# Moving one pair of down-weight magnitude sums into the first batch's slot routine

A Trainium2 kernel in Tile, reviewed for correctness before it was run.

## The reference

~~~python
import numpy as np
import jax
import jax.numpy as jnp
def _softmax(x, axis=-1):
    return jax.nn.softmax(x, axis=axis)
def _gelu(x):
    return jax.nn.gelu(x, approximate=True)
def _silu(x):
    return jax.nn.silu(x)
def _sigmoid(x):
    return jax.nn.sigmoid(x)
def _layernorm(x, axis=-1, eps=1e-05):
    m = jnp.mean(x, axis=axis, keepdims=True)
    v = jnp.var(x, axis=axis, keepdims=True)
    return (x - m) / jnp.sqrt(v + eps)
def _scatter_add(tgt, idx, src, axis=0):
    return tgt.at[idx].add(src)
def _segment_sum(src, seg, n):
    return jax.ops.segment_sum(src, seg, n)
kernel_name = 'mk_cond_seq_d1_seqx_r2_8b4419'
def setup_inputs(seed: int=0):
    np.random.seed(seed)
    _w = jnp.asarray
    def _rec_inputs():
        import jax
        import jax.numpy as jnp
        _rk = jax.random.key(seed)
        x = -0.0003929 + 0.9999 * jax.random.normal(jax.random.fold_in(_rk, 1), (4, 1024, 512), jnp.float32)
        _lenS = 1024 - jax.random.randint(jax.random.fold_in(_rk, 7), (4,), 0, max(1, 1024 // 4) + 1, jnp.int32)
        _lenS2 = 1024 - jax.random.randint(jax.random.fold_in(_rk, 8), (4,), 0, max(1, 1024 // 4) + 1, jnp.int32)
        cond_256 = -0.0209273 + 1.04763 * jax.random.normal(jax.random.fold_in(_rk, 11), (4, 128), jnp.float32)
        return (x, cond_256)
    x, cond_256 = _rec_inputs()
    def _L0_cond_setup():
        import jax, jax.numpy as jnp
        import numpy as np
        EPS = 1e-06
        def act_quant(x):
            scale = 127.0 / jnp.clip(jnp.max(jnp.abs(x), axis=-1, keepdims=True), 1e-05, None)
            return jnp.clip(jnp.round(x * scale), -128.0, 127.0) / scale
        def weight_quant(w):
            scale = 1.0 / jnp.clip(jnp.mean(jnp.abs(w)), 1e-05, None)
            return jnp.clip(jnp.round(w * scale), -1.0, 1.0) / scale
        key = jax.random.key(seed)
        k0, k1, k2, k3, k4 = jax.random.split(key, 5)
        B, S, D, FF, C = (4, 2048, 512, 2048, 128)
        return {'x': jax.random.normal(k0, (B, S, D), jnp.float32), 'cond': jax.random.normal(k1, (B, C), jnp.float32), 'norm_w': jax.random.normal(k2, (D, C), jnp.float32) * 0.02, 'up_w': jax.random.normal(k3, (2 * FF, D), jnp.float32) * 0.02, 'down_w': jax.random.normal(k4, (D, FF), jnp.float32) * 0.02}
    _L0_cond_all = _L0_cond_setup()
    _L0_cond_in = {k: v for k, v in _L0_cond_all.items() if k in ('norm_w', 'up_w', 'down_w')}
    del _L0_cond_all
    return {'x': x, 'cond_256': cond_256, 'L0_cond_norm_w': _L0_cond_in['norm_w'], 'L0_cond_up_w': _L0_cond_in['up_w'], 'L0_cond_down_w': _L0_cond_in['down_w']}
def reference(x, cond_256, L0_cond_norm_w, L0_cond_up_w, L0_cond_down_w):
    import jax
    import jax.numpy as jnp
    def _L0_cond_ref(x, cond, norm_w, up_w, down_w):
        import jax, jax.numpy as jnp
        import numpy as np
        EPS = 1e-06
        def act_quant(x):
            scale = 127.0 / jnp.clip(jnp.max(jnp.abs(x), axis=-1, keepdims=True), 1e-05, None)
            return jnp.clip(jnp.round(x * scale), -128.0, 127.0) / scale
        def weight_quant(w):
            scale = 1.0 / jnp.clip(jnp.mean(jnp.abs(w)), 1e-05, None)
            return jnp.clip(jnp.round(w * scale), -1.0, 1.0) / scale
        scale = cond @ norm_w.T + 1.0
        ms = jnp.mean(x * x, axis=-1, keepdims=True)
        h = x * (scale[:, None, :] * jax.lax.rsqrt(ms + EPS))
        u = h @ up_w.T
        val, gate = jnp.split(u, 2, axis=-1)
        h = val * jax.nn.gelu(gate, approximate=False)
        hq = h + jax.lax.stop_gradient(act_quant(h) - h)
        wq = down_w + jax.lax.stop_gradient(weight_quant(down_w) - down_w)
        y = hq @ wq.T
        return y + x
    x = _L0_cond_ref(x, cond_256, L0_cond_norm_w, L0_cond_up_w, L0_cond_down_w)
    return x
_drawn_inputs = setup_inputs
def setup_inputs(seed=0):
    import zlib
    import numpy as np
    out = dict(_drawn_inputs(seed))
    spreads = {}
    factors = {}
    for name, (base, spread) in spreads.items():
        noise = np.random.default_rng([zlib.crc32(name.encode()), seed]).standard_normal(out[name].shape)
        drawn = base * np.exp(spread * noise) if base else spread * noise
        out[name] = jnp.asarray(drawn.astype(out[name].dtype))
    for name, factor in factors.items():
        out[name] = (out[name] * factor).astype(out[name].dtype)
    return out
~~~

## The kernel before

This version passed the check below.

Parts that the change does not touch are left out, as marked.

~~~python
from contextlib import ExitStack
from itertools import islice, zip_longest
import concourse.bass as bass
import concourse.tile as tile
from concourse import bass_isa, mybir
from concourse.masks import make_identity
from concourse._compat import with_exitstack
F32 = mybir.dt.float32
F16 = mybir.dt.float16
BF16 = mybir.dt.bfloat16
F8 = mybir.dt.float8e4
I32 = mybir.dt.int32
AF = mybir.ActivationFunctionType
ALU = mybir.AluOpType
AX = mybir.AxisListType
PSUM = bass.MemoryType.PSUM
P = 128
EXPONENT = 0x7F800000
MAGIC = 1.5 * 2.0**23
EPS = 1e-6
W_UP = 2.0**12
X_UP = 2.0**8
C_ALL = 7
PLACE = {4: 0, 5: 1, 6: 2, 2: 3, 3: 4, 0: 5, 1: 6}
Y_FROM, Y_TO = 3, 5
W_AT = {
# ... lines 27 to 39 left out
):
    nc = tc.nc
    PE, ACT, DVE, POOL, SP = nc.tensor, nc.scalar, nc.vector, nc.gpsimd, nc.sync
    B, S, D = x.shape
    C = cond.shape[1]
    FF = down_w.shape[1]
    TOK = 512
    HALF = D // 2
    NA = TOK // P
    NK = D // P
    NJ = FF // P
# ... lines 51 to 53 left out
    cpool = ctx.enter_context(tc.tile_pool(name="const", bufs=1))
    sm = ctx.enter_context(tc.tile_pool(name="small", bufs=2))
    wpool = ctx.enter_context(tc.tile_pool(name="work", bufs=2))
    psum = ctx.enter_context(tc.tile_pool(name="psum", bufs=2, space=PSUM))
    ident = cpool.tile([P, P], F32, name="ident")
    neghalf = cpool.tile([P, 4], F32, name="neghalf")
    DVE.memset(neghalf, -0.5)
    emask = cpool.tile([P, 2], I32, name="emask")
    DVE.memset(emask, EXPONENT)
    undo = cpool.tile([P, 4], F32, name="undo")
# ... lines 64 to 66 left out
    unmagic = cpool.tile([P, 1], F32, name="unmagic")
    DVE.memset(unmagic, -MAGIC)
    one = cpool.tile([P, 1], F32, name="one")
    DVE.memset(one, 1.0)
    ones = one.to_broadcast([P, P])
    R = cpool.tile([P, 2, NA * 2048], F32, name="R")
    M_AT = NA * C_ALL * HALF
    NSLOT = NJ + 2
    H = cpool.tile([P, NSLOT, 2, TOK], F32, name="H")
    wd = cpool.tile([P, 2, 4, NJ // 2, P], BF16, name="wd")
    wd8 = wd.bitcast(F8).rearrange("p c k j (o y) -> p c k j o y", y=2)
    SXY = cpool.tile([P, 2, 7, 2, HALF], F16, name="SXY")
# ... lines 79 to 100 left out
    XP = R[:, 0, 0:4096].bitcast(F16)
    XP = XP.rearrange("p (l k t) -> p l k t", l=2, k=NK)
# ... lines 103 to 106 left out
    FAST = NJ - 2
# ... lines 108 to 120 left out
    def bank(tag, bufs, shape=None, name=None):
        return psum.tile(shape or [P, TOK], F32, name=name or tag, tag=tag, bufs=bufs)
    def po_bank(name, shape=None):
        return bank("po", 3, shape, name)
    scT = cpool.tile([P, NK, B], F32, name="scT")
    dx = cpool.tile([P, B], F32, name="dx")
    ux = cpool.tile([P, B], F32, name="ux")
# ... lines 128 to 160 left out
    def cond_largest(b0, b1):
# ... lines 162 to 164 left out
        mx = sm.tile([P, B], F32, name=f"mx_{b0}", tag="mx")[:, : b1 - b0]
# ... lines 166 to 173 left out
    def cond_range_steps(pm, b0, b1):
        n = b1 - b0
        dg = sm.tile([B, B], F32, name=f"dg_{b0}", tag="dg")[:n, :n]
        yield dg
        d4 = sm.tile([B, 1], F32, name=f"d4_{b0}", tag="d4")[:n]
# ... lines 179 to 200 left out
    def cond_rows():
        pr = po_bank("pr", [NK * B, P])
        PE.transpose(pr, scT.rearrange("p k b -> p (k b)"), ident)
        rows = sm.tile([NK * B, P], F32, name="rows", bufs=1)
        DVE.tensor_copy(rows, pr)
        SP.dma_start(out=rows_dram, in_=rows)
    def cond_load_scale(b):
        sc = wpool.tile([P, D], F32, name=f"sc_{b}", tag="sc", bufs=1)
# ... lines 209 to 215 left out
    sw = cpool.tile([P, NJ, 2], F32, name="sw")
    sg0 = sm.tile([P, NJ, 2], F32, name="sg_0", tag="sg")
    up_v = up_w.rearrange("(t j p) d -> j p t d", t=2, p=P)
    W_SLOT = {1: 12, 2: 13, 0: 14}
    W_EARLY = {3: 11, 4: 6, 5: 7, 6: 9, 7: 10, 8: 11}
    ROW_SLOT = {2: 16, 3: 8, 4: 15, 5: 16}
# ... lines 222 to 232 left out
    BY_SUM = 3
    def row_place(j):
        return H[:, ROW_SLOT.get(j, 15 + j % 2)]
    def w_largest(j, t0=0, t1=2):
        t = slice(t0, t1)
        am = sm.tile([P, 2], F32, name=f"wam_{j}_{t0}", tag="wam")[:, t]
# ... lines 239 to 245 left out
    def w_factor_steps(j, am, t0=0, t1=2):
# ... lines 247 to 253 left out
        if j not in iv:
            iv[j] = sm.tile([P, 2], F32, name=f"iv_{j}", tag="iv", bufs=3)
# ... lines 256 to 269 left out
    ROWS = 2
    LATE = 6
# ... lines 272 to 326 left out
    def s_parts(j):
        if j >= FAST:
            if j not in s_rows:
                s_rows[j] = [
                    wpool.tile([P, 2, 2, HALF], F16, name=f"s_rows_{j}_{n}", tag="xr") for n in range(2)
# ... lines 332 to 380 left out
    wmean = cpool.tile([P, 1], F32, name="wmean")
    wsc = cpool.tile([P, 1], F32, name="wsc")
    wsum = cpool.tile([P, 2 * NK], F32, name="wsum")
    HF = FF // 2
    ND = 2 * NK
# ... lines 386 to 392 left out
    def d_sum(n):
        jk = wpool.tile([P, HF], BF16, name=f"djk_{n}", tag="gm", bufs=1)
        ACT.activation(jk, d_part(n), AF.Abs, accum_out=wsum[:, n : n + 1])
    def d_total():
        part = sm.tile([P, 1], F32, name="wpart", bufs=1)
# ... lines 398 to 406 left out
    def d_fetch(n):
        if n == 2:
            v = H[:, NJ].rearrange("p h t -> p (h t)")
        else:
            tag = ("xn", "xt", None, "nx", "xn", "xt", "nx", "xn")[n]
            v = wpool.tile([P, HF], F32, name=f"dn_{n}", tag=tag, bufs=1)
# ... lines 413 to 417 left out
    def d_sign(n):
        y = n % 2
        if y == 0:
            tn[n // 2] = wpool.tile([P, HF], BF16, name=f"tn_{n}", tag="xr")
# ... lines 422 to 428 left out
    D_SUMS = [("T1", "B12", "B11"), ("T2", "B22", "T1"), ("T3", "B22", "B12"), ("T4", "B21", "T2")]
# ... lines 430 to 436 left out
    class Tokens:
        def __init__(self, b, a, at=None, nx_at=None):
            self.b, self.a = b, a
            if at is None:
                if b == 1 and a % 2:
                    v = wpool.tile([P, 2 * TOK], F32, name=f"xa_{b}_{a}", tag="am", bufs=1)
                    self.xn = v.rearrange("p (h d) -> p h d", h=2)
                else:
                    self.xn = wpool.tile([P, 2, D], F32, name=f"xn_{b}_{a}", tag="xn", bufs=1)
                self.xt = wpool.tile([P, 4, HALF], F32, name=f"xt_{b}_{a}", tag="xt", bufs=1)
# ... lines 447 to 453 left out
        def norm(self):
            b, a = self.b, self.a
            jk = self.xt.rearrange("p (h n) d -> p h (n d)", h=2)
            ssq = sm.tile([P, 2], F32, name=f"ssq_{b}_{a}", tag="ssq")
            self.rs = sm.tile([P, 2], F32, name=f"rs_{b}_{a}", tag="rs")
# ... lines 459 to 489 left out
        def high(self):
            if self.nx_at is None:
                self.nx = wpool.tile(
# ... lines 493 to 509 left out
    TERMS = [(w, 1 - w, k) for w in (1, 0) for k in range(2)] + [(0, 0, k) for k in range(2)]
    FIRST = {0: (0, 0), 1: (2, 0), 2: (2, 1)}
# ... lines 512 to 542 left out
    TMP = [H[:, 5], H[:, 14], H[:, 4], H[:, 12], H[:, 8]]
# ... lines 544 to 553 left out
    def gains(b):
        sg[b] = sm.tile([P, NJ, 2], F32, name=f"sg_{b}", tag="sg")
# ... lines 556 to 562 left out
    WHOLE = 6
    def plain_half(j, h, between=nothing):
# ... lines 565 to 568 left out
        t1 = wpool.tile([P, TOK], F32, name=f"g_{j}_{h}", tag="t1")
# ... lines 570 to 574 left out
    def plain_first(between):
# ... lines 576 to 590 left out
        t1 = wpool.tile([P, TOK], F32, name="g_0_0", tag="t1")
# ... lines 592 to 596 left out
    ):
        up = g < B * NJ
        prev = live.pop(g - 1, None)
        def first_value():
            product(5, g, cur["A"], False, True)
            cur["t2"] = wpool.tile([P, TOK], F32, name=f"t2_{g}", tag="t2")
            ACT.copy(cur["t2"], cur["A"])
        if up:
# ... lines 605 to 612 left out
            cur["v"] = wpool.tile([P, TOK], F32, name=f"v_{g}", tag="v")
# ... lines 614 to 617 left out
            cur["t1"] = wpool.tile([P, TOK], F32, name=f"t1_{g}", tag="t1")
# ... lines 619 to 645 left out
    def pair_max(b, i, h):
# ... lines 647 to 651 left out
        def largest():
            gm.append(wpool.tile([P, TOK], F32, name=f"gm_{b}_{i}_{h}", tag="gm", bufs=1))
            DVE.tensor_reduce(gm[0], v, AX.X, ALU.max, apply_absolute_value=True)
        return [largest, lambda: DVE.tensor_tensor(m, m, gm[0], ALU.max)]
    ready = sm.tile([P, 1], F32, name="ready", bufs=1)
# ... lines 657 to 659 left out
    def am_tile(b):
        return wpool.tile([P, 2 * TOK], F32, name=f"am_{b}", tag="am", bufs=1)
# ... lines 662 to 674 left out
    FOLD = 16
    def token_row(h, am):
        few = sm.tile([P, TOK // FOLD], F32, name=f"few_{h}", tag="few")[:FOLD]
# ... lines 678 to 680 left out
    def token_fold(h, few):
        row = wpool.tile([P, TOK], F32, name=f"row_{h}", tag="gm", bufs=1)[0:1]
# ... lines 683 to 721 left out
    def down_load(b, h, a):
        xr = wpool.tile([P, D], F32, name=f"xr_{b}_{h}_{a}", tag="xr")
# ... lines 724 to 797 left out
            xr = self.xrs[h][:, c]
            DVE.scalar_tensor_tensor(xr, v, self.dq[:, n : n + 1], xr, ALU.mult, ALU.add)
    ctx.enter_context(tc.manual_schedule())
    start_t = sm.tile([P, 1], F32, name="start_t", bufs=1)
    eps = sm.tile([P, 1], F32, name="eps", bufs=1)
    DVE.memset(eps, EPS)
    ACT.dma_start(out=cn, in_=cond)
    SP.dma_start(out=nw, in_=norm_w.rearrange("(k p) c -> p k c", p=P))
    ACT.activation(start_t, one, AF.Sqrt)
    X0 = H[:, 4:8].rearrange("p s h d -> p (s h) d")
    def first_load(n, m=1):
        SP.dma_start(
            out=X0[:, n : n + m],
            in_=xf[n * P : (n + m) * P, :].rearrange("(s p) d -> p s d", p=P),
        )
    ssq0 = sm.tile([P, 8], F32, name="ssq0", bufs=1)
    rs0 = sm.tile([P, 8], F32, name="rs0", bufs=1)
    def first_sum(n, eng=ACT):
        v, j, a = X0[:, n], junk[:, n % 4], ssq0[:, n : n + 1]
        if eng is ACT:
            ACT.activation(j, v, AF.Square, accum_out=a)
        else:
            eng.scalar_tensor_tensor(j, v, 1.0, v, ALU.mult, ALU.mult, accum_out=a)
    def rsqrt_root(n, m):
        z = sm.tile([P, m], F32, name=f"newton_{n}", bufs=1)
        ACT.activation(z, ssq0[:, n : n + m], AF.Sqrt, scale=1.0 / D, bias=eps)
        return z
    def rsqrt_steps(n, m, z):
        t, y = ssq0[:, n : n + m], rs0[:, n : n + m]
        ms = sm.tile([P, m], F32, name=f"mean_sq_{n}", bufs=1)
        DVE.reciprocal(y, z)
        yield
        DVE.tensor_scalar(ms, t, 1.0 / D, EPS, ALU.mult, ALU.add)
        yield
        DVE.tensor_tensor(z, y, y, ALU.mult)
        yield
        DVE.scalar_tensor_tensor(z, z, -0.5, ms, ALU.mult, ALU.mult)
        yield
        DVE.scalar_tensor_tensor(y, z, 1.5, y, ALU.add, ALU.mult)
    def first_scale(n, eng):
        r = rs0[:, n : n + 1]
        if eng is ACT:
            ACT.activation(X0[:, n], X0[:, n], AF.Copy, scale=r)
        else:
            eng.tensor_scalar(X0[:, n], X0[:, n], r, 1.0, ALU.mult, ALU.mult)
    def first_turn(n, pts):
        for k in range(NK):
            c = (n % NA) * P
            PE.transpose(pts[k][:, c : c + P], X0[:, n, k * P : (k + 1) * P], ident)
    def first_high(h, k, pt):
        c = slice(h * TOK, (h + 1) * TOK)
        ACT.activation(XP[:, 0, k, c], pt, AF.Copy, scale=scT[:, k, 0:1])
    def first_low(h, k, pt, eng=DVE):
        c = slice(h * TOK, (h + 1) * TOK)
        eng.scalar_tensor_tensor(
            XP[:, 1, k, c], pt, scT[:, k, 0:1], XP[:, 0, k, c], ALU.mult, ALU.subtract
        )
    def keep_warm(n):
        pz = bank("A", 2, name="pz")
        for i in range(n):
            PE.matmul(pz, warm[:, :P], warm, start=True, stop=True)
    first_load(0, 2)
    first_load(2, 2)
    w_load(0)
    first_load(4, 2)
    first_load(6, 2)
    w_load(1)
    w_load(2)
    keep_warm(3)
    pc = cond_first_row()
    cond_turn()
    keep_warm(5)
    cond_scale(0, pc)
    mx = cond_largest(0, 1)
    pm = cond_over(mx, 0, 1, "A")
    first_sum(0)
    first_sum(1, DVE)
    root = rsqrt_root(0, 2)
    cond_scale_rest()
    keep_warm(4)
    steps = cond_range_steps(pm, 0, 1)
    dg = next(steps)
    next(steps)
    next(steps)
    in_turn(rsqrt_steps(0, 2, root), steps)
    pd = cond_spread(dg, 0, 1, "A")
    keep_warm(7)
    first_sum(2)
    first_sum(3, DVE)
    am = w_largest(0, 1, 2)
    root = rsqrt_root(2, 2)
    factor = w_factor_steps(0, am, 1, 2)
    in_turn(rsqrt_steps(2, 2, root), islice(factor, 2))
    first_scale(0, ACT)
    first_scale(1, ACT)
    in_turn(factor)
    first_scale(3, DVE)
    first_scale(2, ACT)
    w_scale(0, (1,))
    cond_undo(pd, 0, 1)
    ptx = [po_bank(f"ptx_0_{k}") for k in range(3)] + [bank("A", 2, name="ptx_0_3")]
    for n in (0, 1, 3, 2):
        first_turn(n, ptx)
    w_turn(0, [bank("E", 2, name=f"pw_0_{t}") for t in (1, 0)], (1,))
    w_range(0, 0, 1)
    first_high(0, 0, ptx[0])
    w_high(0, (1,))
    w_scale(0, (0,))
    first_sum(4, DVE)
    w_low(0, (1,))
    w_gain(0)
    first_high(0, 1, ptx[1])
    first_high(0, 2, ptx[2])
    first_high(0, 3, ptx[3])
    first_sum(5)
    w_range(1)
    w_gain(1)
    w_scale(1, (0,))
    first_low(0, 0, ptx[0])
    def second_part():
        w_turn(0, ts=(0,))
        w_high(0, (0,))
        w_low(0, (0,))
        w_scale(1, (1,))
        first_sum(6)
        first_sum(7)
        first_low(0, 1, ptx[1])
        first_low(0, 2, ptx[2])
        rsqrt(ssq0[:, 4:8], rs0[:, 4:8], DVE)
        first_low(0, 3, ptx[3])
        ACT.activation(start_t, neghalf[:, 0:1], AF.Gelu)
    D_SUM = {0: (4, 5), 1: (6, 7), 2: (2, 3), 3: (0, 1)}
    D_LATE = [
        ((0, "x"), d_round, 2), ((0, "x"), d_sign, 2), ((0, "y"), d_round, 3),
        ((1, "x"), d_sign, 3), ((1, "x"), d_round, 4), ((1, "y"), d_sign, 4),
        ((2, "x"), d_round, 5), ((2, "x"), d_sign, 5), ((2, "y"), d_round, 6),
        ((3, "x"), d_sign, 6), ((3, "x"), d_round, 7), ((3, "y"), d_sign, 7),
    ]
    D_MOVES = {
        0: ((d_turn, 0),),
        1: ((d_turn, 1), (d_fetch, 6)),
        2: ((d_turn, 2), (d_fetch, 7)),
        4: ((d_turn, 3),),
    }
    T0_STEPS = {
        (1, 1): [
            lambda: t0_whole(0, 0, 0), lambda: t0_whole(1, 0, 1),
            lambda: t0_sum(2, 1, 0, ALU.subtract),
        ],
        (2, 0): [
            lambda: t0_whole(3, 2, 1), lambda: t0_sum(3, 3, 1, ALU.subtract),
            lambda: t0_sum(0, 3, 0, ALU.add),
        ],
        (2, 1): [lambda: t0_whole(1, 2, 0), lambda: t0_sum(4, 1, 0, ALU.subtract)],
        (3, 0): [
            lambda: t0_high(3, 3), lambda: t0_high(0, 2),
            lambda: t0_low(2, 1), lambda: t0_low(3, 3), lambda: t0_low(0, 2),
        ],
        (5, 1): [lambda: t0_high(4, 0), lambda: t0_low(4, 0)],
    }
    D_MEAN = 4
    TOKENS = {5: 0, 7: 1, 9: 2, 11: 3}
    LARGEST = {
        4: ((0, 0), (0, 1)), 5: ((1, 0), (1, 1)), 7: ((2, 0), (2, 1)), 9: ((3, 0), (3, 1)),
        13: ((4, 0), (4, 1)), 14: ((5, 0), (5, 1)), 15: ((6, 0), (6, 1)),
    }
    toks = {}
    def largest(j):
        for i, h in LARGEST.get(j, ()):
            for f in pair_max(0, i, h):
                f()
    def next_tokens(j):
        if j in TOKENS:
            toks[j] = toks[j + 1] = Tokens(1, TOKENS[j])
            toks[j].load()
    def t0_steps(j, h):
        for f in T0_STEPS.get((j, h), ()):
            f()
    def s_all(j):
        s_high(j)
        s_low(j, POOL)
        s_spill(j)
    def first_batch(j, sc):
        if j + 2 <= LATE:
            w_load(j + 4)
        if j >= 3:
            next_tokens(j + 2)
        t = toks.get(j)
        odd = t is not None and j not in TOKENS
        ahead = j + 2 >= FAST
        n = j + 2
        rows = LATE <= n < NJ
        if j + 1 < LATE:
            s_sums(j + 1)
        elif rows:
            s_sums(n, DVE if n >= FAST else POOL)
        if j + 3 < NJ:
            w_range(j + 3)
            w_gain(j + 3)
        plain_half(j, 0)
        if j == D_MEAN:
            part = d_total()
        largest(j)
        t0_steps(j, 1)
        if n < LATE:
            w_scale(n)
            w_rows(n)
        if j + 1 < LATE:
            s_all(j + 1)
        if j + 2 == FAST:
            s_high(FAST)
            s_low(FAST, POOL)
            s_turn(FAST)
        if j == 12:
            d_fetch(0)
        if t and not odd:
            t.norm()
        if t and not odd:
            t.scale(sc)
            if j < 11:
                t.sums()
        if j + 2 > LATE and j + 5 < NJ:
            w_load(j + 5)
        if odd:
            t.high()
            t.low(DVE)
        if odd and j + 2 < FAST:
            t.turn()
        plain_half(j, 1)
        t0_steps(j, 2)
        if j + 2 == FAST:
            s_spill(FAST)
        if j + 2 > FAST:
            s_high(j + 2)
            s_low(j + 2, POOL)
            s_turn(j + 2)
            d_fetch(1)
            s_spill(j + 2)
            toks[j - 1].turn()
        if j == 3:
            pd = cond_spread(dg, 1, B, "po")
            cond_undo(pd, 1, B)
            cond_rows()
        if j == D_MEAN:
            d_mean(part)
        own = rows and j + 1 >= LATE and not ahead
        rows = rows and not ahead
        def next_rows():
            if LATE <= j + 3 < NJ:
                w_scale(j + 3)
                w_rows(j + 3)
        if odd:
            next_rows()
        if own:
            s_high(n)
            s_low(n, POOL)
        if j == 11:
            t.sums()
        if not odd:
            next_rows()
        if own:
            s_spill(n)
        elif rows:
            s_sums(n)
            s_all(n)
            w_load(j + 5)
        for n in D_SUM.get(j, ()):
            d_sum(n)
        if j == NJ - 3:
            s_load_x(NJ)
            s_load_y(NJ)
            gains(1)
    def first_fast(j):
        last = j == NJ - 1
        def x():
            if last:
                d_round(1)
                d_sign(0)
            else:
                d_round(0)
        def y():
            if last:
                d_sign(1)
        def z():
            largest(j)
        slot(j, x, y, z)
        if last:
            s_load_x(j + 2)
            d_fetch(4)
            d_fetch(5)
        else:
            d_fetch(2)
            d_fetch(3)
    def second_slot():
        w_turn(1)
        w_high(1)
        first_scale(4, ACT)
        first_scale(5, DVE)
        w_low(1)
    def other_half():
        ptx = [po_bank(f"ptx_1_{k}") for k in range(3)] + [bank("A", 2, name="ptx_1_3")]
        for n in range(NA, 2 * NA):
            first_turn(n, ptx)
        for k in range(NK):
            first_high(1, k, ptx[k])
            first_low(1, k, ptx[k])
    plain_first({6: second_part, 16: second_slot})
    w_load(3)
    for n in range(4, ND):
        d_load(n)
    for n in (2, 3):
        d_load(n)
    first_scale(6, ACT)
    first_scale(7, DVE)
    w_range(2)
    w_gain(2)
    plain_half(1, 0, other_half)
    w_load(4)
    w_load(5)
    s_sums(0)
    w_scale(2)
    w_range(3)
    w_gain(3)
    w_rows(2)
    s_all(0)
    s_sums(1)
    plain_half(0, 1)
    w_scale(3)
    mx = cond_largest(1, B)
    w_rows(3)
    s_all(1)
    s_sums(2)
    t0_steps(1, 1)
    plain_half(1, 1)
    w_range(4)
    w_gain(4)
    t0_high(2, 1)
    w_scale(4)
    t0_steps(2, 0)
    for n in D_SUM[0]:
        d_sum(n)
    plain_half(2, 0)
    pm = cond_over(mx, 1, B, "po")
    w_load(6)
    for n in (0, 1):
        d_load(n)
    w_range(5)
    w_gain(5)
    dg = cond_range(pm, 1, B)
    w_rows(4)
    s_all(2)
    s_sums(3)
    t0_steps(2, 1)
    for n in D_SUM[1]:
        d_sum(n)
    plain_half(2, 1)
    t0_steps(3, 0)
    s_all(3)
    for n in D_SUM[2]:
        d_sum(n)
    for j in range(3, FAST):
        if j == 4:
            sc = cond_load_scale(1)
        if j == 5:
            cond_bring(1, sc)
        first_batch(j, sc if j >= 4 else None)
    for j in range(FAST, NJ):
        first_fast(j)
    PIECES = [
        (0, 0), (0, 1), (1, 0), (1, 1), (2, 0), (2, 1), (3, 1), (4, 1), (5, 1), (6, 1), (7, 1),
        (3, 0), (4, 0), (5, 0), (6, 0), (7, 0),
    ]
    BY_VECTOR = {(0, 0), (0, 1), (1, 0), (4, 0), (6, 0), (7, 0), (7, 1)}
    DOWN = {10: 0, 11: 1, 12: 2, 13: 3}
    SLOT_US = 9.07
    PAIR_US = 6.2 - 5.1
    D_SUM_AT = {(1, 9): ((0,), (2,)), (1, 10): ((1, 3), ())}
    D_SUM_US = 2.3
    OWN_US = 3.0
    class Filler:
        def __init__(self):
            self.items = []
        def add(self, slot, cost, f, due=None):
            self.items.append((slot, cost, f, due))
        def run(self, now, budget):
            n = 0
            while n < len(self.items):
                slot, cost, f, due = self.items[n]
                assert due is None or now <= due, (now, due)
                if slot > now or (cost > budget and due != now):
                    n += 1
                    if slot <= now:
                        break
                    continue
                del self.items[n]
                budget -= cost
                f(now)
            return budget
    AFTER = {"x": "y", "y": "z"}
    def after(now, n=1):
        j, p = now
        for _ in range(n):
            j, p = (j, AFTER[p]) if p in AFTER else (j + 1, "x")
        return j, p
    def add_pair(dve, act, b, i, h, at, then=None):
        steps = pair_max(b, i, h)
        for n, f in enumerate(steps):
            def go(now, f=f, last=n == len(steps) - 1):
                f()
                if last and then:
                    then(now)
            dve.add(at, 1.25 if n == 0 else 0.72, go)
    def add_pieces(dve, act, b, s, pieces, at):
        for i, h in pieces:
            slot = min(2 * i + 2, min(DOWN) - (2 if h else 1))
            def go(now, i=i, h=h, slot=slot):
                quant_scale(b, i, h, s)
                if (i, h) in BY_VECTOR:
                    quant_round(b, i, h)
                else:
                    act.add(after(now), 1.05, lambda now: quant_up(b, i, h), (slot, "y"))
                    act.add(after(now), 1.05, lambda now: quant_down(b, i, h), (slot, "y"))
            cost = 1.29 + (0.8 if (i, h) in BY_VECTOR else 0)
            dve.add(at, cost, go, (slot, "z" if (i, h) in BY_VECTOR else "x"))
    spare = []
    def old_places(a):
        if a == 0:
            v = wpool.tile([P, 2, D], F32, name="sq_0", tag="xn", bufs=1)
            u = wpool.tile([P, 4, HALF], F32, name="sr_0", tag="xt", bufs=1)
            u = u.rearrange("p n d -> p (n d)")
            spare.append(u[:, D:])
            return v[:, 0], v[:, 1], u[:, :D]
        if a == 1:
            v = wpool.tile([P, C_ALL, 2, HALF], F16, name="sq_1", tag="nx", bufs=1)
            v = v.rearrange("p c l d -> p (c l d)").bitcast(F32)
            return [v[:, n * D : (n + 1) * D] for n in range(3)]
        v = h_slots(B * NJ, 2).rearrange("p s h t -> p (s h) t")
        spare.append(v[:, 3])
        return [v[:, n] for n in range(3)]
    state = {}
    for b in range(1, B):
        dve, act = Filler(), Filler()
        if b > 1:
            gains(b)
        am = am_tile(b - 1)
        dq = state[b - 1] = sm.tile([P, 2 * NA], F32, name=f"dq_{b}", tag="dq")
        if b == 1:
            for at, f, n in D_LATE:
                act.add(at, 1.1, lambda now, f=f, n=n: f(n))
        last_pair = NJ // 2 - 1
        for h in range(2):
            add_pair(
                dve, act, b - 1, last_pair, h, (0, "xz"[h]),
                lambda now, h=h: token_max(b - 1, h, am),
            )
        for h in range(2):
            for cost, f in token_scale(h, am):
                dve.add((1, "x"), cost, lambda now, f=f: f())
        add_pieces(dve, act, b - 1, am, PIECES, (2, "x"))
        for i in range(NJ // 2 - 1):
            for h in range(2):
                add_pair(dve, act, b, i, h, (2 * i + 3, "x"))
        steps = {}
        pairs = {}
        if b + 1 < B:
            sc = cond_load_scale(b + 1)
            bring = lambda b=b, sc=sc: cond_bring(b + 1, sc)
            steps[1, "z"] = [(bring, (0.4, 0))]
            p0 = b * NJ + 12
            plan = [
                (None, p0, ((6, "z"), (7, "x"), (7, "y"), (9, "y"), (10, "x"), (10, "z"))),
                (p0 + 4, None, ((9, "y"), (10, "x"), (10, "y"), (11, "y"), (12, "x"), (12, "x"))),
                (None, None, ((10, "y"), (11, "x"), (11, "y"), (13, "x"), (13, "y"), (13, "z"))),
                (p0 + 2, p0 + 4, ((9, "z"), (12, "x"), (12, "y"), (14, "x"), (14, "y"), (14, "z"))),
            ]
            for a, (at, nx_at, places) in enumerate(plan):
                def make(a=a, at=at, nx_at=nx_at, b=b):
                    toks[a] = Tokens(b + 1, a, at, nx_at)
                    toks[a].load()
                fs = [
                    make,
                    lambda a=a: toks[a].norm(),
                    lambda a=a, sc=sc: toks[a].scale(sc),
                    lambda a=a: toks[a].high(),
                    lambda a=a: toks[a].low(DVE),
                    lambda a=a: toks[a].turn(),
                ]
                costs = ((0, 0), (0, 1.6), (0, 1.5), (0, 2.1), (2.6, 0), (0, 0))
                for place, f, c in zip(places, fs, costs):
                    steps.setdefault(place, []).append((f, c))
        for j in range(NJ):
            g = b * NJ + j
            down = b + 1 < B and j in DOWN
            if down:
                pair, a = pairs[j], DOWN[j]
                xrs = [down_load(b - 1, h, a) for h in range(2)]
            early_sums, late_sums = D_SUM_AT.get((b, j), ((), ()))
            left = SLOT_US + PAIR_US * down - OWN_US + 0.4
            more = D_SUM_US * len(late_sums) + 0.7 * (j + 1 == min(DOWN) and b + 1 < B)
            left -= D_SUM_US * len(early_sums) + more
            mine = {p: [sum(c[e] for _, c in steps.get((j, p), ())) for e in range(2)] for p in "xyz"}
            left -= sum(mine[p][0] for p in "xyz")
            act_left = {"x": 2.7, "y": 2.2 if down or b == 1 and j in (5, 6) else 1.1, "z": 0}
            def run(p):
                nonlocal left
                for f, _ in steps.get((j, p), ()):
                    f()
                if p == "x":
                    cap = min(left, 3.9 - mine["x"][0] - (0 if down else mine["y"][0] + more))
                    left -= cap - dve.run((j, p), cap)
                elif p == "z":
                    left = dve.run((j, p), left)
                if p != "z":
                    act.run((j, p), act_left[p] - mine[p][1])
            def early():
                if down:
                    pair.first([po_bank(f"po_{b}_{a}_{n}") for n in range(3)])
                    pair.sums(None, h_slots(g)[:, 0, 1])
                d_sums(early_sums)
            def next_pair():
                if b + 1 < B and j + 1 in DOWN:
                    pairs[j + 1] = Pair(b - 1, DOWN[j + 1])
                    pairs[j + 1].sum1(h_slots(g + 1)[:, 0, 0])
            def more_sums():
                next_pair()
                d_sums(late_sums)
            mid = [nothing] * 3
            if j + 1 == min(DOWN):
                mid[0] = more_sums
            if down:
                mid = [
                    lambda: (next_pair(), pair.third(xrs, dq), d_sums(late_sums)),
                    pair.fourth,
                    lambda: (loads(), pair.fifth()),
                ]
            def loads():
                if NJ + 2 <= g + 2 < B * NJ:
                    moves = D_MOVES.get(j, ()) if b == 1 else ()
                    s_load_x(
                        g + 2, [lambda f=f, n=n: f(n) for f, n in moves]
                    )
                if NJ + 1 <= g + 1 < B * NJ:
                    s_load_y(g + 1)
            if b + 1 == B and j in DOWN and DOWN[j] < 3:
                pairs[DOWN[j]] = Pair(b - 1, DOWN[j])
                places = old_places(DOWN[j])
                pairs[DOWN[j]].sum1(places[0])
                pairs[DOWN[j]].sums(*places[1:])
            if j == 4:
                token_turn(b - 1, am)
            if j == 5:
                bring_dq = token_undo(b - 1, dq)
            if j == 6:
                bring_dq()
            if j == NJ - 1:
                get_ready()
            elif b == 1 and j == 0:
                get_ready()
            slot(g, lambda: run("x"), lambda: run("y"), lambda: run("z"), early, mid)
            if not down:
# ... lines 1358 to 1361 left out
    dq = sm.tile([P, 2 * NA], F32, name="dq_end", tag="dq")
    last = NJ // 2 - 1
    XO = SXY.rearrange("p s c w f -> p (s c w f)").bitcast(F32)
    OLD_AT = {(0, 1): 1792, (1, 1): 2304, (0, 2): 2816, (1, 2): 0, (0, 3): 512}
# ... lines 1366 to 1416 left out
    XR = R[:, (b - 1) % 2, 0 : 2 * NA * D].rearrange("p (n d) -> p n d", d=D)
# ... lines 1418 to 1480 left out
_INS = ["x", "cond_256", "L0_cond_norm_w", "L0_cond_up_w", "L0_cond_down_w"]
_OUTS = [((4, 1024, 512), "float32")]
def kernel(**inputs):
# ... lines 1484 to 1490 left out
    for name in _INS:
        a = _np.ascontiguousarray(inputs[name])
        arrays[f"in_{name}_dram"] = a
        args.append(nc.dram_tensor(f"in_{name}_dram", a.shape, _mybir.dt.from_np(a.dtype), kind="ExternalInput").ap())
    for i, (shape, dtype) in enumerate(_OUTS):
        dt = _mybir.dt.from_np(_np.dtype(dtype))
        args.append(nc.dram_tensor(f"out_{i}_dram", shape, dt, kind="ExternalOutput").ap())
# ... lines 1498 to 1503 left out
~~~

## The change

The mean of |down_w| is built from eight partial sums that the Scalar engine takes while the first batch runs. The change takes the pair `D_SUM[2]` out of the straight-line code before slot 3. It issues the pair inside `first_batch(3)`, right after the first half of that slot's plain product. The Scalar engine can then serve slot 3's first half sooner, and the sums still finish well before `d_total()` in slot 4.

~~~diff
--- before.py
+++ after.py
@@ -994,8 +994,10 @@
         if j + 3 < NJ:
             w_range(j + 3)
             w_gain(j + 3)
         plain_half(j, 0)
+        for n in D_SUM[2] if j == 3 else ():
+            d_sum(n)
         if j == D_MEAN:
             part = d_total()
         largest(j)
         t0_steps(j, 1)
@@ -1152,10 +1154,8 @@
         d_sum(n)
     plain_half(2, 1)
     t0_steps(3, 0)
     s_all(3)
-    for n in D_SUM[2]:
-        d_sum(n)
     for j in range(3, FAST):
         if j == 4:
             sc = cond_load_scale(1)
         if j == 5:
~~~

## The check

The check is the build for the chip, then a run in the instruction-level simulator with its race detector on. The run must end, and the outputs must be finite and agree with the reference within bounds. The ways it can end:

A. it passes
B. a data race: two accesses to the same memory (SBUF, PSUM or DRAM) that nothing orders, a PSUM bank conflict among them
C. a semaphore race: a wait that different increments can meet, or an increment or clear that is not ordered with a wait and can change what the wait sees
D. deadlock or hang: instructions wait on each other for ever, whether the build finds the cycle, the simulator stops, or the run times out
E. NaN or inf turns up in an output or on the way
F. wrong values: finite, but they differ from the reference by more than the check allows
G. a read of memory that was never written or still holds another tile's data, or an access out of bounds
H. the build refuses the kernel: no space, an operand or instruction that the hardware rules do not allow, or a check of the builder such as low-precision accumulation
I. the chip stops the program with an error

## The review, before the run

**Data moved by the change.** `d_sum(2)` and `d_sum(3)` read `d_part(2)` and `d_part(3)`, loaded after `plain_first`. They write `wsum[:, 2:4]`, which `d_total()` reads at `j == D_MEAN`, one slot later. That order still holds.

What now runs before them is `w_load(7)` (to `H[:, 10]`), the load of `Tokens(1, 0)`, `s_sums(4)`, `w_range(6)`, `w_gain(6)` and `plain_half(3, 0)`. The place of `d_part` is not shown. The load order and the free half `R[:, 1]` suggest that none of these touches it.

**Slots.** `djk_n` uses tag `gm` with `bufs=1`. Other `gm` users start with `largest(5)`, so the order of first writes in that tag is unchanged.

**Engine order and numerics of the sums.** The sums stay on ScalarE and wait only on old DMAs and on the previous `djk`. Their values do not depend on position.

**Python scope, the least trusted place.** `first_batch` sets `n = j + 2` near its top and uses it after the inserted lines:
- The insertion is `for n in D_SUM[2] if j == 3 else (): d_sum(n)`. It parses as intended, but it rebinds that same local `n`.
- For `j != 3` the tuple is empty and `n` survives.
- For `j == 3`, `n` is 5 before the loop and 3 after it, since `D_SUM[2]` is `(2, 3)`.
- The older loop `for n in D_SUM.get(j, ())` rebinds `n` too, but only after its last use as a slot number.

The next use is `if n < LATE: w_scale(n); w_rows(n)`. In slot 3 it should prepare weight slot 5. It now runs `w_scale(3)` and `w_rows(3)` a second time, and nothing else prepares slot 5, because `next_rows` starts at 6. `rows` and `own` were derived from 5 or come out false, so they do no further harm.

**Consequences.**
- Slot 5's transposed weights are never made, so `plain_half(5, …)` reads whatever an earlier slot left there.
- `row_place(3)` is `H[:, 8]`, which is also `TMP[4]`. `t0_sum(4, 1, 0, …)` filled it at step (2, 1), and `t0_high(4, 0)` and `t0_low(4, 0)` read it at step (5, 1). The second `w_rows(3)` probably overwrites it in between.
- `w_scale(3)` acts on `H[:, 11]`, which `w_load(8)` does not replace until slot 4. The body is hidden, but the sibling `first_scale` scales in place and space is tight. The first pass probably brings each row's maximum to 2^12–2^13 (`W_UP`, with the exponent taken by `emask`).
- With weights of spread 0.02, a row maximum near 0.066 gives a factor near 2^16. A second pass puts ordinary elements above 1e8, far past fp16's 65504.
- The high part then becomes inf and the low part `w - hi` becomes -inf. `plain_half(3, 1)` follows and would multiply these, and inf minus inf gives NaN in batch 0's h, which carries through gelu and quantisation to the output.

If the scaling instead leaves the raw weights intact, the second pass is harmless. Slot 5 and the clobbered `H[:, 8]` then still make the result wrong, finite or not.

**Deadlock over `iv`.** The tag has `bufs=3`, and the repeat keeps `iv[3]` alive past the first write of `iv[6]`. `w_scale(4)` precedes `w_range(5)`, and `iv[5]` loses its later reader. At `iv[6]` at least one of the three slots is therefore free, provided slots come from a free pool. Strict rotation would make `iv[6]` wait for `iv[3]`.

**Races and semaphores.** Every access goes through tracked tiles, so the misdirected work is still ordered. No PSUM tile or hand-written semaphore is changed.

**Never-written memory.** Slot 5's transposed weights probably live in a ring that earlier slots have filled, so stale finite data is likelier than unwritten bytes.

Chances: A 3%, B 2%, C 1%, D 7%, E 55%, F 27%, G 3%, H 1%, I 1%.

Forecast: E

## The result

The version produced NaN or inf.

~~~text
NonfiniteError: H_80 has 17220 nonfinite elements, 13.1378173828125%
~~~

## The repair

A later version passed the same check. Against the failing version:

~~~diff
--- before.py
+++ after.py
@@ -989,20 +989,20 @@
         rows = LATE <= n < NJ
         if j + 1 < LATE:
             s_sums(j + 1)
         elif rows:
             s_sums(n, DVE if n >= FAST else POOL)
         if j + 3 < NJ:
             w_range(j + 3)
             w_gain(j + 3)
         plain_half(j, 0)
-        for n in D_SUM[2] if j == 3 else ():
-            d_sum(n)
+        for m in D_SUM[2] if j == 3 else ():
+            d_sum(m)
         if j == D_MEAN:
             part = d_total()
         largest(j)
         t0_steps(j, 1)
         if n < LATE:
             w_scale(n)
             w_rows(n)
         if j + 1 < LATE:
             s_all(j + 1)
~~~

## Why

**The fault** is a rebound Python name. `first_batch` sets `n = j + 2` near its top, and in the call for slot 3 (`j == 3`, the first trip of `for j in range(3, FAST)`) that makes `n` 5. After `plain_half(j, 0)` the failing version runs:

`for n in D_SUM[2] if j == 3 else ():`

`D_SUM[2]` is `(2, 3)`. A `for` loop in a function binds its variable in that function's scope, so `n` is 3 when the loop ends. In every other trip the tuple is empty and `n` keeps its value. The wrong value is therefore confined to this trip, though its effects reach later ones.

**What is built from it.** The next use of the name is `if n < LATE:`, with `LATE = 6`. The test holds for 5 and for 3, so the branch is still taken, but `w_scale(n)` and `w_rows(n)` are emitted for weight slot 3 instead of slot 5. The flag `rows = LATE <= n < NJ` was computed earlier from 5 and is false. `own` is false with it, so the later uses of `n` under those flags do not run.

Two things follow in the emitted program:

- Slot 5 is never scaled or turned into rows. Slots 2, 3 and 4 are handled by the straight-line code, and `next_rows` starts at `j + 3 = 6`. Among the printed lines this branch is the only one that serves 5. The call for `j == 4` then runs `s_sums(5)` and `s_all(5)`, and the call for `j == 5` runs `plain_half(5, 0)`, on whatever the places of row 5 already held. `ROW_SLOT` gives `H[:, 16]` to both 2 and 5.
- Slot 3 is scaled and turned a second time. `row_place(3)` is `H[:, 8]`, which is also `TMP[4]`. By its arguments, `t0_sum(4, 1, 0, ALU.subtract)` at step (2, 1) fills that place, and `t0_high(4, 0)` and `t0_low(4, 0)` use it at step (5, 1). The second `w_rows(3)` comes between them.

**The message.** 17220 elements at 13.1378173828125% means a checked operand of 131072 elements. That is the size of one float32 slot of `H`, 128 × 2 × 512. Other views have the same count, such as one half of two neighbouring slots, or half a slot read as float16. It is far smaller than all of `H`.

**What stays open.** The bodies of `w_scale`, `w_rows`, `plain_half` and the `t0_` helpers are left out, so the instruction that first met nonfinite data cannot be named. A second power-of-two scaling that overflows float16 is a plausible source. However, the estimate of a second factor near 2^16 would overflow almost every element of row 3. Under that estimate, a share of 13% does not fit a float16 operand holding only that row. The stale row of slot 5 and the overwritten `H[:, 8]` remain possible sources or contributors.

**The repair** is the rename in two lines: `for m in D_SUM[2] if j == 3 else ():` and `d_sum(m)`. With it `n` stays 5, so `w_scale(5)` and `w_rows(5)` come back and the repeat for slot 3 disappears. This cures the fault and does not merely silence the check. The sums keep their new place after `plain_half(j, 0)` and the version passes, so moving `d_sum(2)` and `d_sum(3)` was harmless in itself. No other line differs.

## On a chip

Yes. By the code, the instruction stream itself repeats slot 3's scaling and rows and omits slot 5's, so a chip would also compute batch 0 from wrong weights. Whether it would show NaN, inf or only wrong finite numbers is not shown.

## The review in hindsight

The forecast and the cause were right. The deciding step was following `n` past the inserted loop: "For `j == 3`, `n` is 5 before the loop and 3 after it". The review then checked that no other call prepares slot 5 and that `rows` and `own` do no further harm.

One point is left open in the account of how NaN arises. The review put ordinary elements of row 3 "above 1e8, far past fp16's 65504" after a second scaling, which would make nearly the whole row overflow. The tool found 13.1% of a 131072-element operand. The magnitude estimate therefore does not by itself explain the message, whose operand is known only as part of `H`, and the review's in-place double scaling remains a guess about hidden code. The chance it left for F reflected that doubt. The 7% for a cycle over `iv` did not materialise in this run.

## What to carry to other kernels

When a loop is inserted into a long Python function that builds a kernel, check whether its variable is already a live local there, and list every later use of that name before its next assignment. Compute the name's value after the loop in every trip where the loop is not empty. Here a guard such as `if n < LATE:` accepted the wrong number as readily as the right one. Semaphores derived from tile accesses can order such misdirected work without complaint, so the fault may show up in the data alone, as it did here.
